# A change to a kernel

A Trainium2 kernel in raw Bass. Each change is traced through the code before it is run; then its result is given, and at the end why.

## The inputs

From the reference program:

~~~python
kernel_name = 'mk_adaln_d2_jaxref_r8_97fc39'
~~~

The reference program's inputs, by name, type and shape:

~~~text
L0_attn_x: float32 [4, 1024, 128]
L0_attn_norm1_g: float32 [128]
L0_attn_norm1_b: float32 [128]
L0_attn_qkv_w: float32 [384, 128]
L0_attn_proj_w: float32 [128, 128]
L0_attn_proj_b: float32 [128]
L0_attn_norm2_g: float32 [128]
L0_attn_norm2_b: float32 [128]
L0_attn_fc1_w: float32 [512, 128]
L0_attn_fc1_b: float32 [512]
L0_attn_fc2_w: float32 [128, 512]
L0_attn_fc2_b: float32 [128]
L0_ffn_shared_up: float32 [2, 64, 128]
L0_ffn_shared_down: float32 [2, 128, 64]
L0_ffn_routed_up: float32 [16, 64, 128]
L0_ffn_routed_down: float32 [16, 128, 64]
L0_ffn_router_w: float32 [16, 128]
L0_c: float32 [4, 128]
L0_wmod: float32 [128, 768]
L1_attn_ln_gamma: float32 [128]
L1_attn_ln_beta: float32 [128]
L1_attn_Wq: float32 [128, 1024]
L1_attn_Wk: float32 [128, 1024]
L1_attn_Wv: float32 [128, 1024]
L1_attn_Wo: float32 [1024, 128]
L1_ffn_gate_W: float32 [8, 128]
L1_ffn_w1_e: float32 [8, 128, 512]
L1_ffn_w3_e: float32 [8, 128, 512]
L1_ffn_w2_e: float32 [8, 512, 128]
L1_ffn_w1_s: float32 [8, 128, 64]
L1_ffn_w3_s: float32 [8, 128, 64]
L1_ffn_w2_s: float32 [8, 64, 128]
L1_c: float32 [4, 128]
L1_wmod: float32 [128, 768]
~~~

## The kernel

This version passes the check below. Parts that the changes do not touch are left out, as marked.

~~~python
from contextlib import ExitStack
import numpy as np
import concourse.bass as bass
from concourse import mybir
F32 = mybir.dt.float32
F32R = mybir.dt.float32r
BF16 = mybir.dt.bfloat16
ACT = mybir.ActivationFunctionType
ALU = mybir.AluOpType
AX = mybir.AxisListType
B, N, D = 4, 1024, 128
T = N // 128
HALF = 512
NHALF = N // HALF
TPH = T // NHALF
EPS_LN = 1e-5
EPS_ATTN = 1e-6
H0, DH0 = 16, 8
HID = 512
FC = HID // 128
E0, K0, SH0 = 16, 4, 2
CH0 = (E0 + SH0) // 2
H1, DH1 = 16, 64
PAIRS = H1 // 2
E1, K1N, F1 = 8, 2, 512
EX1 = E1 + 1
FCH = F1 // 128
UNITS = FCH * NHALF
WBUF = 2
NEXT = 3
RING = 4
DHIGH = 1
J_SCALE = 3
NSCALE = 4
NCHUNK = 8
MODS = 6
GW = 16
NAUX = 32
MROW = 96
KEXACT = MROW + 2
ST_AT, EXP_AT, PV_AT, COPIED_AT, NORM_AT, UNIT_AT, PLOW_AT = 1, 1, RING, 1, 1, 2, 1
MAX_TILES = [([], []), ([], []), ([], []), ([0], [1]), ([2], [3]), ([4], [5]), ([6], [7]), ([], [])]
C_IDENT, C_DIST, C_MASK, C_SLOPE = 0, 128, 256, 384
C_SELB = C_SLOPE + 3 * H1
C_SELD = C_SELB + (CH0 - 1) * 128
C_AUXQ = C_SELD + (EX1 + 1) * 128
C_END = C_AUXQ + N
def split12(x):
    x = x.astype(np.float32)
    c = (x * np.float32(4097)).astype(np.float32)
    hi = (c - (c - x)).astype(np.float32)
    return hi, (x - hi).astype(np.float32)
def cut8(x):
    return (x.astype(np.float32).view(np.uint32) & np.uint32(0xFFFF0000)).view(np.float32)
def constants():
    c = np.zeros((128, C_END), np.float32)
    i = np.arange(128)
    c[:, C_IDENT:C_IDENT + 128] = np.eye(128)
    c[:, C_DIST:C_DIST + 128] = -np.abs(i[:, None] - i[None, :])
    c[:, C_MASK:C_MASK + 128] = (i[:, None] // DH0) == (i[None, :] // DH0)
    slope = (np.float32(2.0) ** (np.float32(-8.0) / np.arange(H1, 0, -1).astype(np.float32))).astype(np.float32)
    s8 = slope * np.float32(DH1 ** 0.5)
    a = cut8(s8)
    m = cut8(s8 - a)
    for h in range(H1):
        c[:, C_SLOPE + 3 * h:C_SLOPE + 3 * h + 3] = [a[h], m[h], s8[h] - a[h] - m[h]]
    for k in range(CH0 - 1):
        for part in range(3):
            c[part * GW + 2 * k, C_SELB + 128 * k:C_SELB + 128 * k + 64] = 1
            c[part * GW + 2 * k + 1, C_SELB + 128 * k + 64:C_SELB + 128 * k + 128] = 1
    for e in range(EX1):
        for part in range(3):
            c[part * GW + e, C_SELD + 128 * e:C_SELD + 128 * e + 128] = 1
    for t in range(T):
        cols = slice(C_AUXQ + 128 * t, C_AUXQ + 128 * t + 128)
        c[64 + t, cols] = 1
        c[64 + T + t, cols] = 1
        c[64 + 2 * T + t, cols] = i
        c[64 + 3 * T + t, cols] = i
    aux = np.zeros((H1, NAUX, N), np.float32)
    j = np.arange(N)
    for t in range(T):
        d = t - j // 128
        base = (-np.sign(d) * (128 * d - j % 128)).astype(np.float32)
        for h in range(H1):
            aux[h, t], aux[h, T + t] = split12(s8[h] * base)
            aux[h, 2 * T + t], aux[h, 3 * T + t] = split12(-s8[h] * np.sign(d).astype(np.float32))
    return c, aux
LN_TAGS = ["a2", "b0", "c0", "c1", "d0"]
TR_TAGS = ["a1", "a2", "b0", "c1", "d0"]
BATCH_SEMS = (
    ["ln_moments", "ln_eps", "ln_rstd", "ln_norm", "modulated", "turned", "hT_dve", "hT_act",
     "x_in", "mod_in", "vec_copied", "next_in", "next_mod",
      "f_moments", "f_eps", "f_rstd", "f_h", "f_xn", "wfc2_scaled", "wdown_scaled", "wo_scaled"]
    + ["q0_mm", "k0_mm", "q0_min", "k0_min", "q0_exp", "k0_exp", "q0_done", "k0_done", "v0_copied",
       "kv_mm", "ks_mm", "kv_masked", "ks_masked", "num_mm", "den_mm", "den_eps", "den_inv", "o0_tok", "o0_turned", "o0_done", "o0_done_a",
       "proj_mm", "h_bias", "x1_done", "x1_bias", "fc1_mm", "fc1_act", "fc2_mm", "x1_scaled", "x_ready", "xa_done"]
    + [f"{t}_{n}" for t in ("rb", "rd") for n in ("mm", "sub", "exp", "steps", "lo", "turned", "rows")]
    + ["up_mm", "bcb_mm", "up_act", "up_gated", "downb_mm", "downb_end", "xb_done"]
    + ["o1_mm", "xc_done"]
    + ["w1_in0", "w1_in1", "gates_in", "silu_gated", "bcd_mm", "w1_mm", "w3_mm", "silu_done", "gu_done",
       "hT_high", "hT_low", "w_high", "w_low", "gu_high", "gu_low", "ydT_copied", "yd_turned",
       "downd_mm", "downd_end", "xd_done"]
    + ["wh_in0", "wh_in1", "aux_in0", "aux_in1", "v_mm", "v_high", "v_low", "p_high", "p_high_v", "p_low", "qk_mm", "q_hi", "k_hi", "k_aux",
       "k_dup", "k_lo", "q_dup", "q_lo", "max_mm", "max_red", "max_both", "m_hi", "m_mid", "m_row", "m_in",
       "st_mm", "exp_done", "pv_done", "o_copied", "s_copied", "s_inv", "o_norm"]
)
def network(nc, a):
    ctx = ExitStack()
    with ctx:
        def sb(name, shape, dt=F32):
            return ctx.enter_context(nc.sbuf_tensor(name, shape, dt))
        S = {n: ctx.enter_context(nc.semaphore(n)) for n in BATCH_SEMS}
        first, last = S[BATCH_SEMS[0]].num, S[BATCH_SEMS[-1]].num
        assert last - first == len(BATCH_SEMS) - 1
        G = {n: ctx.enter_context(nc.semaphore(n)) for n in
             ("weights_in", "modw_in", "consts_in", "c_silu", "mod_mm", "modT_mm", "mod_abs", "mod_sgn",
              "mod_pm", "mod_one", "mod_out", "modT_copied", "set_done", "pool_set", "batch_ended", "batch_open", "x_out", "passed")}
        wqkv0 = sb("wqkv0", [128, 3 * D])
        wproj = sb("wproj", [128, D])
        wfc1 = sb("wfc1", [128, HID])
        wfc2 = sb("wfc2", [128, FC, D])
        wup = sb("wup", [128, CH0, 128])
        wdown = sb("wdown", [128, CH0, D])
        wrout = sb("wrout", [128, E0])
        wgate = sb("wgate", [128, E1])
        wo = sb("wo", [128, PAIRS, D])
        vecs = sb("vecs", [128, 4 + FC + 2])
        biasb = sb("biasb", [128, 2, D])
        identf = sb("identf", [128, 128])
        identb = sb("identb", [128, 128], BF16)
        distb = sb("distb", [128, 128], BF16)
        mask = sb("mask", [128, 128])
        diagb = sb("diagb", [128, 3 * H1, 128], BF16)
        selb = sb("selb", [128, CH0 - 1, 128], BF16)
        seld = sb("seld", [128, EX1 + 1, 128], BF16)
        zerob = sb("zerob", [128, HALF], BF16)
        onecol = sb("onecol", [128, 1])
        halfneg = sb("halfneg", [128, T])
        modT = sb("modT", [128, 2 * MODS, B])
        modv = sb("modv", [128, 2 * MODS])
        modb = sb("modb", [128, 2 * MODS, D])
        x = sb("x", [128, T, D])
        xn = sb("xn", [128, T, D])
        h = sb("h", [128, T, D])
        hT = sb("hT", [128, N])
        A = sb("A", [128, 8, N])
        cT = sb("cT", [128, 2, B])
        cs = sb("cs", [128, 2, B])
        stats = sb("stats", [128, T, 6])
        mv = sb("mv", [128, T, 2])
        veps = sb("veps", [128, T])
        rstd = sb("rstd", [128, T])
        rmax = sb("rmax", [128, 3, T])
        rlog = sb("rlog", [128, T, GW])
        rexp = sb("rexp", [128, T, GW])
        prob = sb("prob", [128, 2, T, GW + 8])
        top8 = sb("top8", [128, T, 8])
        hit = sb("hit", [128, T, GW + 8])
        gate = sb("gate", [128, 3, T, GW])
        gparts = sb("gparts", [128, T, 3 * GW], BF16)
        grows = sb("grows", [128, N], BF16)
        whead = [sb(f"whead{s}", [128, 3 * DH1]) for s in range(2)]
        auxin = sb("auxin", [96, N])
        Ka = [sb(f"Ka{s}", [128, N], F32R) for s in range(2)]
        Kb = [sb(f"Kb{s}", [128, N], F32R) for s in range(2)]
        Qa = [sb(f"Qa{s}", [128, N], F32R) for s in range(2)]
        Qb = [sb(f"Qb{s}", [128, N], F32R) for s in range(2)]
        Vh = [sb(f"Vh{s}", [128, T, 128], F32R) for s in range(2)]
        Vl = [sb(f"Vl{s}", [128, T, 128], F32R) for s in range(2)]
        pfull = sb("pfull", [128, 2, N])
        R = sb("R", [128, RING + 2, N], F32R)
        opair = sb("opair", [128, N])
        spair = sb("spair", [128, N])
        small = opair[:, 0:256].rearrange("p (a b) -> p a b", b=128)
        mhalf = sb("mhalf", [128, NHALF, T])
        mneg = sb("mneg", [128, T])
        mparts = sb("mparts", [128, T, 2], BF16)
        wex = [sb(f"wex{i}", [128, 3 * F1]) for i in range(WBUF)]
        P = ctx.enter_context(nc.psum_tensor("P", [128, 8, HALF], F32))
        def tok_(t):
            return t.rearrange("p (t d) -> p t d", d=D)
        phigh = [R[:, i, :] for i in range(RING)]
        plow = [R[:, RING + i, :] for i in range(2)]
        rows_r = R[:, :, :].rearrange("p a b -> p (a b)")
        wh, wl = ([rows_r[:, (2 * j + i) * 3 * F1:(2 * j + i + 1) * 3 * F1] for i in range(WBUF)] for j in range(2))
        hTh, hTl = Kb[0], Qb[0]
        guh, gul = Kb[1], Qb[1]
        gatesb = [opair, spair]
        xnext, modnext = tok_(A[:, 5, :]), A[:, 6, 0:2 * D].rearrange("p (m d) -> p m d", d=D)
        pflat = pfull[:, :, :].rearrange("p a b -> p (a b)")
        wfc2s = pflat[:, 0:FC * D].rearrange("p (c d) -> p c d", d=D)
        wdowns = pflat[:, FC * D:(FC + CH0) * D].rearrange("p (c d) -> p c d", d=D)
        wos = xn
        silu, gsilu, gu = A[:, 0, :], A[:, 1, :], A[:, 2, :]
        def banks(i, n=2, rows=slice(0, 128)):
            return P[rows, i:i + n, :].rearrange("p a b -> p (a b)")
        def tiles(i):
            return P[:, i:i + 2, :].rearrange("p a (t d) -> p (a t) d", d=D)
        def half(t, i):
            return t[:, i * HALF:(i + 1) * HALF]
        def tok(t):
            return t.rearrange("p (t d) -> p t d", d=D)
        def over(v, shape):
            return v.unsqueeze(1).to_broadcast(shape)
        def col(v, n):
            return v.unsqueeze(2).to_broadcast([128, T, n])
        vpsum = P[:, 6, :].rearrange("p (t d) -> p t d", d=DH1)
        def wait_high(e, n, j):
            if j < DHIGH:
                e.wait_ge(S["p_high_v"], n * DHIGH + j + 1)
            else:
                e.wait_ge(S["p_high"], n * (T - DHIGH) + j - DHIGH + 1)
        def bank_t(i, t):
            return P[:, i + t // TPH, (t % TPH) * D:(t % TPH + 1) * D]
        def end_batch(e, b):
            e.drain().then_inc(G["batch_ended"], 1)
            v = e.snap(b + 2) if not isinstance(b, int) else b + 2
            e.wait_ge(G["batch_open"], v)
            e.sem_inc(G["passed"], 1)
        block = ctx.enter_context(nc.Block())
        NLOAD = 11
        NSET, NPOOL = 2, 10
        @block.sync
        def _(sp):
            sp.dma_start(cT[:, :, :], a["cT"]).then_inc(G["modw_in"], 16)
            sp.dma_start(modb[:, :, :].rearrange("p a b -> p (a b)"), a["wmod"]).then_inc(G["modw_in"], 16)
            def load_rows(b):
                sp.dma_start(A[:, 5, :].rearrange("p (t d) -> p t d", d=D), a["x"][b]).then_inc(S["next_in"], 16)
            def load_mods(b):
                sp.dma_start(modnext, a["modrows"].rearrange("b (m d) -> b m d", d=D)[b, 0:2].partition_broadcast(128)).then_inc(S["next_mod"], 16)
            load_rows(0)
            sp.dma_start(A[:, 0:5, :].rearrange("p a b -> p (a b)")[:, 0:C_END], a["consts"]).then_inc(G["consts_in"], 16)
            for dst, src in ((wqkv0[:, :], a["wqkv0"]), (wproj[:, :], a["wproj"]), (wfc1[:, :], a["wfc1"]),
                             (wfc2[:, :, :], a["wfc2"]), (wup[:, :, :], a["wup"]), (wdown[:, :, :], a["wdown"]),
# ... lines 236 to 244 left out
            def meet(v):
                sp.wait_ge(G["batch_ended"], v)
                sp.sem_inc(G["passed"], 1)
                sp.sem_clear(range(first, last + 1))
                sp.drain().then_inc(G["batch_open"], 1)
# ... lines 250 to 261 left out
                def load_head(g, s):
                    sp.dma_start(whead[s][:, :], a["whead"][g]).then_inc(S[f"wh_in{s}"], 16)
                def load_aux(g, s):
                    sp.dma_start(auxin[64:96, :], a["aux"][g]).then_inc(S[f"aux_in{s}"], 16)
# ... lines 266 to 308 left out
        def _(pool):
# ... lines 310 to 320 left out
            def front_root(r, nth):
                pool.wait_ge(S["f_eps"], 2 * r + nth)
                pool.tensor_tensor(rstd[:, 0:2], veps[:, 0:2], halfneg[:, 0:2], ALU.pow).then_inc(S["f_rstd"], 1)
# ... lines 324 to 332 left out
            with pool.Fori(0, B) as b:
                def scale(out, w, m, sem):
                    pool.tensor_tensor(out, w, over(modb[:, m, :], list(w.shape)), ALU.mult).then_inc(S[sem], 1)
# ... lines 336 to 338 left out
                def inverse_root(tag):
                    for i in range(NHALF):
                        ts = slice(i * TPH, (i + 1) * TPH)
                        pool.wait_ge(S["ln_eps"], NHALF * LN_TAGS.index(tag) + i + 1)
                        pool.tensor_tensor(rstd[:, ts], veps[:, ts], halfneg[:, ts], ALU.pow).then_inc(S["ln_rstd"], 1)
# ... lines 344 to 348 left out
                def apply_inverse(p, c):
                    pool.wait_ge(S["o_copied"], 2 * p + 2 + COPIED_AT)
                    pool.wait_ge(S["s_inv"], p * NCHUNK + (c + 1) * NCHUNK // NSCALE)
                    cols = slice(c * N // NSCALE, (c + 1) * N // NSCALE)
                    pool.tensor_tensor(A[:, p, cols], opair[:, cols], spair[:, cols], ALU.mult).then_inc(S["o_norm"], 1)
                def low_parts(p, has_last):
                    for j in range(2 * T):
                        k = 2 * T * p + j
                        wait_high(pool, 2 * p + j // T, j % T)
                        pool.wait_ge(S["pv_done"], k - 1 + PV_AT)
                        pool.tensor_tensor(plow[j % 2], pfull[:, j % 2, :], phigh[j % RING].bitcast(F32), ALU.subtract).then_inc(S["p_low"], 1)
                        if has_last and J_SCALE <= j < J_SCALE + NSCALE:
                            apply_inverse(p - 1, j - J_SCALE)
                pool.sem_inc(S["o_norm"], NORM_AT)
                low_parts(0, False)
# ... lines 364 to 368 left out
                def low_weights(n, q, m):
                    pool.wait_ge(S["w_high"], 3 * n + m + 1)
                    cols = slice(m * F1, (m + 1) * F1)
                    pool.tensor_tensor(wl[q][:, cols], wex[q][:, cols], wh[q][:, cols].bitcast(F32), ALU.subtract).then_inc(S["w_low"], 1)
                def expert(n, q, r=None):
                    for u in range(UNITS):
                        i = u % 2
                        if r is not None and u in (2, 6):
                            front_root(r, 1 if u == 2 else 2)
                        pool.wait_ge(S["silu_done"], n * UNITS + u + 1 + UNIT_AT)
                        if u == 0:
                            pool.wait_ge(S["gates_in"], n * NHALF + NHALF)
                        pool.wait_ge(S["gu_done"], n * UNITS + u - 1 + UNIT_AT)
                        pool.tensor_tensor(half(gsilu, i), half(silu, i), half(gatesb[q], i), ALU.mult).then_inc(S["silu_gated"], 1)
                        if NEXT < u <= NEXT + 3:
                            low_weights(n + 1, 1 - q, u - NEXT - 1)
# ... lines 385 to 393 left out
        def _(dve):
            tens = [128, T, D]
            cst = A[:, 0:5, :].rearrange("p a b -> p (a b)")
            def half_moments(tag, i, src):
                nth = NHALF * LN_TAGS.index(tag) + i
                for t in range(i * TPH, (i + 1) * TPH):
                    dve.bn_stats(stats[:, t, :], src[:, t, :]).then_inc(S["ln_moments"], 1)
                dve.wait_ge(S["ln_moments"], (2 * nth + 1) * TPH)
                for t in range(i * TPH, (i + 1) * TPH):
                    dve.bn_aggr(mv[:, t, :], stats[:, t, :]).then_inc(S["ln_moments"], 1)
                dve.wait_ge(S["ln_moments"], (2 * nth + 2) * TPH)
                ts = slice(i * TPH, (i + 1) * TPH)
                dve.tensor_scalar(veps[:, ts], mv[:, ts, 1], EPS_LN, None, ALU.add).then_inc(S["ln_eps"], 1)
            def half_norm(tag, i, src, dst):
                dve.wait_ge(S["ln_rstd"], NHALF * LN_TAGS.index(tag) + i + 1)
                for t in range(i * TPH, (i + 1) * TPH):
                    dve.tensor_scalar(dst[:, t, :], src[:, t, :], mv[:, t, 0:1], rstd[:, t:t + 1],
                                      ALU.subtract, ALU.mult).then_inc(S["ln_norm"], 1)
            def residual(dst, bank, src, i, sem):
                ts = slice(i * TPH, (i + 1) * TPH)
                dve.tensor_tensor(dst[:, ts, :], P[:, bank + i, :].rearrange("p (t d) -> p t d", d=D), src[:, ts, :], ALU.add).then_inc(S[sem], 1)
                dve.wait_ge(S[sem], i + 1)
            def hT_half(tag, bank, scale, bias):
                dve.wait_ge(S["turned"], NHALF * TR_TAGS.index(tag) + 1)
                dve.tensor_scalar(half(hT, 0), P[:, bank, :], scale, bias, ALU.mult, ALU.add).then_inc(S["hT_dve"], 1)
# ... lines 419 to 452 left out
                dve.tensor_tensor(lo, r1, mid, ALU.subtract).then_inc(S[f"{tag}_lo"], 1)
                dve.wait_ge(S[f"{tag}_turned"], 1)
                dve.tensor_copy(grows[0:3 * GW, :], P[0:3 * GW, bank2, :].bitcast(BF16)).then_inc(S[f"{tag}_rows"], 1)
            def moments(src, r, nth):
                dve.sem_inc(G["passed"], 1)
                for i in range(2):
                    dve.bn_stats(stats[:, i, :], src[:, 2 * r + i, :]).then_inc(S["f_moments"], 1)
                dve.wait_ge(S["f_moments"], 8 * r + 4 * nth - 2)
                dve.sem_inc(G["passed"], 1)
                for i in range(2):
                    dve.bn_aggr(mv[:, i, :], stats[:, i, :]).then_inc(S["f_moments"], 1)
                dve.wait_ge(S["f_moments"], 8 * r + 4 * nth)
                dve.tensor_scalar(veps[:, 0:2], mv[:, 0:2, 1], EPS_LN, None, ALU.add).then_inc(S["f_eps"], 1)
            def scaled(dst, src, r, nth, sem):
                dve.wait_ge(S["f_rstd"], 2 * r + nth)
                for i in range(2):
                    dve.tensor_scalar(dst[:, 2 * r + i, :], src[:, 2 * r + i, :], mv[:, i, 0:1], rstd[:, i:i + 1],
                                      ALU.subtract, ALU.mult).then_inc(S[sem], 1)
            def front(r, part):
                if part == 0:
                    dve.wait_ge(S["next_in"], 16)
                    moments(xnext, r, 1)
                elif part == 1:
                    scaled(h, xnext, r, 1, "f_h")
                    dve.wait_ge(S["next_mod"], 16)
                    for step, (m, op) in enumerate(((1, ALU.mult), (0, ALU.add))):
                        dve.wait_ge(S["f_h"], 6 * r + 2 * step + 2)
                        for i in range(2):
                            hi_ = h[:, 2 * r + i, :]
                            dve.tensor_tensor(hi_, hi_, modnext[:, m, :], op).then_inc(S["f_h"], 1)
                elif part == 2:
                    dve.wait_ge(S["f_h"], 6 * r + 6)
                    moments(h, r, 2)
                else:
                    scaled(xn, h, r, 2, "f_xn")
            def first_moments(src, nth):
                for t in range(T):
                    dve.bn_stats(stats[:, t, :], src[:, t, :]).then_inc(S["f_moments"], 1)
                dve.wait_ge(S["f_moments"], (2 * nth - 1) * T)
                for t in range(T):
                    dve.bn_aggr(mv[:, t, :], stats[:, t, :]).then_inc(S["f_moments"], 1)
                dve.wait_ge(S["f_moments"], 2 * nth * T)
                dve.tensor_scalar(veps[:, :], mv[:, :, 1], EPS_LN, None, ALU.add).then_inc(S["f_eps"], 1)
            def first_norm(dst, src, nth, sem):
                dve.wait_ge(S["f_rstd"], nth)
                for t in range(T):
                    dve.tensor_scalar(dst[:, t, :], src[:, t, :], mv[:, t, 0:1], rstd[:, t:t + 1],
                                      ALU.subtract, ALU.mult).then_inc(S[sem], 1)
            dve.wait_ge(S["next_in"], 16)
            first_moments(xnext, 1)
            rows = A[0:B, 6:8, :].rearrange("p a b -> p (a b)")[:, 0:2 * MODS * D]
            dve.wait_ge(G["mod_mm"], 1)
            dve.tensor_copy(rows, P[0:B, 0:3, :].rearrange("p a b -> p (a b)")).then_inc(G["mod_abs"], 1)
            dve.wait_ge(G["mod_abs"], 1)
            r3 = rows.rearrange("p (m d) -> p m d", d=D)
            gs = r3[:, 2::3, :]
            tmp = h[0:B, 0:4, :]
            sg = xn[0:B, 0:4, :]
            dve.scalar_tensor_tensor(tmp, gs, -1.0, gs, ALU.mult, ALU.max).then_inc(G["mod_abs"], 1)
            dve.tensor_scalar(sg, gs, 0.0, 2.0, ALU.is_ge, ALU.mult).then_inc(G["mod_abs"], 1)
            dve.wait_ge(G["mod_abs"], 3)
            dve.tensor_scalar(tmp, tmp, 0.25, None, ALU.max).then_inc(G["mod_sgn"], 1)
            dve.tensor_scalar(sg, sg, -1.0, None, ALU.add).then_inc(G["mod_sgn"], 1)
            dve.wait_ge(G["mod_sgn"], 2)
            dve.tensor_tensor(gs, tmp, sg, ALU.mult)
            dve.tensor_scalar(r3[:, 1::3, :], r3[:, 1::3, :], 1.0, None, ALU.add).then_inc(G["mod_one"], 1)
            dve.wait_ge(G["consts_in"], 16)
            dve.tensor_copy(identf[:, :], cst[:, C_IDENT:C_IDENT + 128])
            dve.tensor_copy(identb[:, :], cst[:, C_IDENT:C_IDENT + 128])
            dve.tensor_copy(distb[:, :], cst[:, C_DIST:C_DIST + 128])
            dve.tensor_copy(mask[:, :], cst[:, C_MASK:C_MASK + 128])
            dve.tensor_copy(selb[:, :, :].rearrange("p a b -> p (a b)"), cst[:, C_SELB:C_SELD])
            dve.tensor_copy(seld[:, :, :].rearrange("p a b -> p (a b)"), cst[:, C_SELD:C_AUXQ])
            for s in range(2):
                dve.tensor_copy(Qa[s][64:96, :], cst[64:96, C_AUXQ:C_END])
                dve.tensor_scalar(Ka[s][96:128, :], cst[96:128, C_AUXQ:C_END], 0.0, 1.0, ALU.mult, ALU.add)\
                    .then_inc(G["set_done"], 1)
            dve.wait_ge(G["modT_mm"], 1)
            dve.tensor_copy(modT[:, :, :], P[:, 3, 0:2 * MODS * B].rearrange("p (m b) -> p m b", b=B)).then_inc(G["modT_copied"], 1)
            dve.wait_ge(G["modT_copied"], 1)
            gT = modT[:, 2::3, :]
            tmpT, sgT = rlog[:, 0:4, 0:B], rexp[:, 0:4, 0:B]
            dve.scalar_tensor_tensor(tmpT, gT, -1.0, gT, ALU.mult, ALU.max).then_inc(G["modT_copied"], 1)
            dve.tensor_scalar(sgT, gT, 0.0, 2.0, ALU.is_ge, ALU.mult).then_inc(G["modT_copied"], 1)
            dve.wait_ge(G["modT_copied"], 3)
            dve.tensor_scalar(tmpT, tmpT, 0.25, None, ALU.max).then_inc(G["modT_copied"], 1)
            dve.tensor_scalar(sgT, sgT, -1.0, None, ALU.add).then_inc(G["modT_copied"], 1)
            dve.wait_ge(G["modT_copied"], 5)
            dve.tensor_tensor(gT, tmpT, sgT, ALU.mult).then_inc(G["modT_copied"], 1)
            dve.tensor_scalar(modT[:, 1::3, :], modT[:, 1::3, :], 1.0, None, ALU.add).then_inc(G["modT_copied"], 1)
            dve.wait_ge(G["modT_copied"], 7)
            first_norm(h, xnext, 1, "f_h")
            dve.wait_ge(S["next_mod"], 16)
            for step, (m, op) in enumerate(((1, ALU.mult), (0, ALU.add))):
                dve.wait_ge(S["f_h"], T + step)
                dve.tensor_tensor(h[:, :, :], h[:, :, :], over(modnext[:, m, :], tens), op).then_inc(S["f_h"], 1)
            dve.wait_ge(S["f_h"], T + 2)
            first_moments(h, 2)
            first_norm(xn, h, 2, "f_xn")
            end_batch(dve, -1)
            with dve.Fori(0, B) as b:
                dve.tensor_copy(modv[:, :], modT[:, :, b]).then_inc(S["vec_copied"], 1)
                dve.wait_ge(S["vec_copied"], 1)
                hT_half("a1", 0, vecs[:, 0:1], vecs[:, 1:2])
                kpsum = P[:, 2:6, :].rearrange("p a (t c) -> p (a t) c", c=2 * D)
                dve.wait_ge(S["k0_mm"], T)
                dve.tensor_scalar(tok(A[:, 2, :]), kpsum[:, :, 0:D], 0.0, None, ALU.min).then_inc(S["k0_min"], 1)
                dve.tensor_copy(tok(A[:, 4, :]), kpsum[:, :, D:2 * D]).then_inc(S["v0_copied"], 1)
                dve.wait_ge(S["k0_exp"], 1)
                dve.scalar_tensor_tensor(tok(A[:, 2, :]), kpsum[:, :, 0:D], 0.0, tok(A[:, 3, :]), ALU.max, ALU.add).then_inc(S["k0_done"], 1)
                dve.wait_ge(S["q0_mm"], 2)
                dve.tensor_scalar(A[:, 0, :], banks(0), 0.0, None, ALU.min).then_inc(S["q0_min"], 1)
                dve.wait_ge(S["q0_exp"], 1)
                dve.scalar_tensor_tensor(A[:, 0, :], banks(0), 0.0, A[:, 1, :], ALU.max, ALU.add).then_inc(S["q0_done"], 1)
                dve.wait_ge(S["ks_mm"], 1)
                by_head = mask[:, :].rearrange("p (h e) -> p h e", e=DH0)[:, :, 0]
                dve.tensor_scalar(small[:, 1, 0:H0], by_head, P[:, 7, 0:1], None, ALU.mult).then_inc(S["ks_masked"], 1)
                dve.wait_ge(S["kv_mm"], 1)
                dve.tensor_tensor(small[:, 0, :], P[:, 6, 0:D], mask[:, :], ALU.mult).then_inc(S["kv_masked"], 1)
                dve.tensor_tensor(h[:, :, :], h[:, :, :], over(biasb[:, 0, :], tens), ALU.add).then_inc(S["h_bias"], 1)
                dve.wait_ge(S["den_mm"], 1)
                dve.tensor_scalar(A[:, 1, 0:T * H0], P[:, 2, 0:T * H0], EPS_ATTN, None, ALU.add).then_inc(S["den_eps"], 1)
                dve.wait_ge(S["den_eps"], 1)
                dve.reciprocal(A[:, 3, 0:T * H0], A[:, 1, 0:T * H0]).then_inc(S["den_inv"], 1)
                dve.wait_ge(S["den_inv"], 1)
                for i in range(NHALF):
                    dve.wait_ge(S["num_mm"], (i + 1) * TPH)
                    z = A[:, 3, i * TPH * H0:(i + 1) * TPH * H0].unsqueeze(2).to_broadcast([128, TPH * H0, DH0])
                    dve.tensor_tensor(half(A[:, 5, :], i).rearrange("p (h e) -> p h e", e=DH0),
                                      P[:, i, :].rearrange("p (h e) -> p h e", e=DH0), z, ALU.mult).then_inc(S["o0_tok"], 1)
                dve.wait_ge(S["o0_turned"], 1)
                dve.tensor_copy(half(A[:, 7, :], 0), P[:, 6, :]).then_inc(S["o0_done"], 1)
                x1 = tok(A[:, 6, :])
                dve.wait_ge(S["h_bias"], 1)
                for i in range(NHALF):
                    dve.wait_ge(S["proj_mm"], (i + 1) * TPH)
                    residual(x1, 4, h, i, "x1_done")
                    half_moments("a2", i, x1)
                for i in range(NHALF):
                    half_norm("a2", i, x1, xn)
                hT_half("a2", 0, vecs[:, 2:3], vecs[:, 3:4])
                dve.tensor_tensor(tok(A[:, 7, :]), tok(A[:, 6, :]), over(biasb[:, 1, :], tens), ALU.add).then_inc(S["x1_bias"], 1)
                dve.wait_ge(S["x1_bias"], 1)
                dve.wait_ge(S["mod_in"], 16)
                dve.tensor_tensor(tok(A[:, 7, :]), tok(A[:, 7, :]), over(modb[:, 2, :], tens), ALU.mult).then_inc(S["x1_scaled"], 1)
                dve.wait_ge(S["x1_scaled"], 1)
                dve.wait_ge(S["x_in"], 16)
                dve.tensor_tensor(x[:, :, :], x[:, :, :], tok(A[:, 7, :]), ALU.add).then_inc(S["x_ready"], 1)
                dve.wait_ge(S["x_ready"], 1)
                for i in range(NHALF):
                    dve.wait_ge(S["fc2_mm"], (i + 1) * TPH)
                    residual(x, 4, x, i, "xa_done")
                    half_moments("b0", i, x)
                for i in range(NHALF):
                    half_norm("b0", i, x, xn)
                hT_half("b0", 6, modv[:, 4:5], modv[:, 3:4])
                router("rb", E0, K0, 7, 7, 0, 1.0)
                for u in range(NHALF, CH0 * NHALF):
                    dve.wait_ge(S["up_act"], u + 1)
                    dve.wait_ge(S["bcb_mm"], u - NHALF + 1)
                    if u - NHALF >= 4:
                        dve.wait_ge(S["downb_mm"], u - 4 + 1)
                    ga_ = A[:, 2 + (u % 4) // 2, (u % 2) * HALF:(u % 2 + 1) * HALF]
                    ac_ = A[:, (u % 4) // 2, (u % 2) * HALF:(u % 2 + 1) * HALF]
                    dve.tensor_tensor(ga_, P[:, 5 + u % 2, :], ac_, ALU.mult).then_inc(S["up_gated"], 1)
                for i in range(NHALF):
                    dve.wait_ge(S["downb_end"], i + 1)
                    residual(x, 0, x, i, "xb_done")
                    half_moments("c0", i, x)
                for i in range(NHALF):
                    half_norm("c0", i, x, xn)
                    ts = slice(i * TPH, (i + 1) * TPH)
                    part = [128, TPH, D]
                    dve.wait_ge(S["ln_norm"], LN_TAGS.index("c0") * T + (i + 1) * TPH)
                    dve.tensor_tensor(h[:, ts, :], xn[:, ts, :], over(modb[:, MODS + 1, :], part), ALU.mult).then_inc(S["modulated"], 1)
                    dve.wait_ge(S["modulated"], 2 * i + 1)
                    dve.tensor_tensor(h[:, ts, :], h[:, ts, :], over(modb[:, MODS, :], part), ALU.add).then_inc(S["modulated"], 1)
                    dve.wait_ge(S["modulated"], 2 * i + 2)
                    half_moments("c1", i, h)
                for i in range(NHALF):
                    half_norm("c1", i, h, xn)
                hT_half("c1", 6, vecs[:, 4 + FC:5 + FC], vecs[:, 5 + FC:6 + FC])
                def invert(p, c):
                    if c == 0:
                        dve.wait_ge(S["s_copied"], 2 * p + 2 + COPIED_AT)
                    cols = slice(c * N // NCHUNK, (c + 1) * N // NCHUNK)
                    dve.reciprocal(spair[:, cols], spair[:, cols]).then_inc(S["s_inv"], 1)
                def prep(s, n, done=None):
                    def high(j):
                        if not (isinstance(n, int) and n == 0):
                            k = T * (n - 1) + j
                            dve.wait_ge(S["exp_done"], k + 1 + EXP_AT)
                            dve.wait_ge(S["pv_done"], k + 1 - RING + PV_AT)
                            dve.tensor_copy(phigh[j], pfull[:, j % 2, :]).then_inc(S["p_high_v"], 1)
                    high(0)
                    dve.wait_ge(S["pv_done"], PV_AT if isinstance(n, int) and n == 0 else T * (n - 1) + PV_AT)
                    dve.wait_ge(S["st_mm"], T * (n - 1) + ST_AT if not (isinstance(n, int) and n == 0) else ST_AT)
                    dve.wait_ge(S[f"aux_in{s}"], 8 * (n - s) + 16)
                    dve.tensor_copy(Ka[s][64:96, :], auxin[64:96, :]).then_inc(S["k_aux"], 1)
                    if done is not None:
                        for c in range(1):
                            invert(done, c)
                    for j in range(1, DHIGH):
                        high(j)
                    dve.wait_ge(S["v_high"], n + 1)
                    dve.tensor_tensor(Vl[s][:, :, 64 * s:64 * s + 64], vpsum, Vh[s][:, :, 64 * s:64 * s + 64].bitcast(F32), ALU.subtract).then_inc(S["v_low"], 1)
                    if done is not None:
                        for c in range(1, 5):
                            invert(done, c)
                    dve.wait_ge(S["q_hi"], n + 1)
                    dve.tensor_tensor(Qb[s][0:64, :], banks(6, 2, slice(0, 64)), Qa[s][0:64, :].bitcast(F32), ALU.subtract).then_inc(S["q_lo"], 1)
                    dve.wait_ge(S["k_hi"], n + 1)
                    dve.tensor_tensor(Kb[s][64:128, :], banks(6, 2, slice(64, 128)), Ka[s][0:64, :].bitcast(F32), ALU.subtract).then_inc(S["k_lo"], 1)
                    dve.tensor_copy(Qb[s][64:128, :], Qa[s][0:64, :].bitcast(F32)).then_inc(S["q_dup"], 1)
                    dve.tensor_copy(Kb[s][0:64, :], Ka[s][0:64, :].bitcast(F32)).then_inc(S["k_dup"], 1)
                    for t in range(T):
                        for i in range(NHALF):
                            dve.wait_ge(S["max_mm"], (n * T + t) * NHALF + i + 1)
                            dve.tensor_reduce(mhalf[:, i, t:t + 1], P[:, 6 + i, :], AX.X, ALU.max, negate=True).then_inc(S["max_red"], 1)
                        if done is not None and t % 2 == 1 and t // 2 < NCHUNK - 5:
                            invert(done, 5 + t // 2)
                    dve.wait_ge(S["max_red"], (n + 1) * T * NHALF)
                    dve.tensor_tensor(mneg[:, :], mhalf[:, 0, :], mhalf[:, 1, :], ALU.min).then_inc(S["max_both"], 1)
                    dve.wait_ge(S["max_both"], n + 1)
                    dve.tensor_copy(mparts[:, :, 0], mneg[:, :]).then_inc(S["m_hi"], 1)
                    dve.wait_ge(S["m_hi"], n + 1)
                    dve.tensor_tensor(mparts[:, :, 1], mneg[:, :], mparts[:, :, 0], ALU.subtract).then_inc(S["m_mid"], 1)
                def sums(s, p):
                    dve.wait_ge(S["pv_done"], (2 * p + s + 1) * T + PV_AT)
                    dve.wait_ge(S["o_norm"], p * NSCALE + NORM_AT)
                    dve.tensor_copy(spair[64 * s:64 * s + 64, :], banks(4, 2, slice(64 - 64 * s, 128 - 64 * s))).then_inc(S["s_copied"], 1)
                dve.sem_inc(S["s_copied"], COPIED_AT)
                prep(0, 0)
                prep(1, 1)
                sums(0, 0)
                with dve.Fori(0, PAIRS - 1) as p:
                    prep(0, 2 * p + 2)
                    sums(1, p)
                    prep(1, 2 * p + 3, p)
                    sums(0, p + 1)
                for j in range(DHIGH):
                    k = T * (H1 - 1) + j
                    dve.wait_ge(S["exp_done"], k + 1 + EXP_AT)
                    dve.wait_ge(S["pv_done"], k + 1 - RING + PV_AT)
                    dve.tensor_copy(phigh[j], pfull[:, j % 2, :]).then_inc(S["p_high_v"], 1)
                sums(1, PAIRS - 1)
                for c in range(NCHUNK):
                    invert(PAIRS - 1, c)
                for i in range(NHALF):
                    dve.wait_ge(S["o1_mm"], (i + 1) * TPH)
                    residual(x, 0, x, i, "xc_done")
                    half_moments("d0", i, x)
                for i in range(NHALF):
                    half_norm("d0", i, x, xn)
                hT_half("d0", 6, modv[:, MODS + 4:MODS + 5], modv[:, MODS + 3:MODS + 4])
                dve.memset(gate[:, 0, :, E1:E1 + 1], 0.5 / E1)
                router("rd", E1, K1N, 2, 3, 1, 0.5)
                def low_unit(c, i):
                    dve.wait_ge(S["gu_high"], c + 1)
                    dve.wait_ge(S["downd_mm"], c - 1 + UNIT_AT)
                    dve.tensor_tensor(half(gul, i), half(gu, i), half(guh, i).bitcast(F32), ALU.subtract).then_inc(S["gu_low"], 1)
                def expert(n, r=None, parts=()):
                    for u in range(UNITS):
                        c, i = n * UNITS + u, u % 2
                        for at, part in parts:
                            if at == u:
                                front(r, part)
                        if not (isinstance(c, int) and c == 0):
                            low_unit(c - 1, 1 - i)
                        dve.wait_ge(S["w3_mm"], c + 1)
                        dve.wait_ge(S["silu_gated"], c + 1 + UNIT_AT)
                        dve.wait_ge(S["gu_low"], c - 1 + UNIT_AT)
                        dve.tensor_tensor(half(gu, i), P[:, 4 + i, :], half(gsilu, i), ALU.mult).then_inc(S["gu_done"], 1)
                dve.wait_ge(S["hT_high"], 1)
                dve.tensor_tensor(hTl[:, :], hT[:, :], hTh[:, :].bitcast(F32), ALU.subtract).then_inc(S["hT_low"], 1)
                dve.sem_inc(S["gu_done"], UNIT_AT)
                dve.sem_inc(S["gu_low"], UNIT_AT)
                expert(0)
                with dve.Fori(0, (EX1 - 1) // 2) as r:
                    expert(2 * r + 1, r, ((1, 0), (3, 1), (5, 2)))
                    expert(2 * r + 2, r, ((1, 3),))
                low_unit(EX1 * UNITS - 1, 1)
                dve.wait_ge(S["downd_end"], NHALF)
                dve.tensor_scalar(A[:, 3, :], banks(0), modv[:, MODS + 5:MODS + 6], None, ALU.mult).then_inc(S["ydT_copied"], 1)
                dve.wait_ge(S["yd_turned"], 1)
                dve.tensor_tensor(x[:, :, :], tiles(2), x[:, :, :], ALU.add).then_inc(S["xd_done"], 1)
                end_batch(dve, b)
        @block.scalar
        def _(act):
            act.wait_ge(G["modw_in"], 32)
            act.activation(cs[:, :, :], cT[:, :, :], ACT.Silu).then_inc(G["c_silu"], 1)
            act.wait_ge(G["weights_in"], 16 * NLOAD)
            def hT_half(tag, bank, scale, bias):
                act.wait_ge(S["vec_copied"], 1)
                act.wait_ge(S["turned"], NHALF * TR_TAGS.index(tag) + 2)
                act.activation(half(hT, 1), P[:, bank + 1, :], ACT.Identity, bias=bias, scale=scale).then_inc(S["hT_act"], 1)
            act.wait_ge(G["set_done"], NSET)
            act.wait_ge(G["pool_set"], NPOOL)
            end_batch(act, -1)
            with act.Fori(0, B) as b:
                hT_half("a1", 0, vecs[:, 0:1], vecs[:, 1:2])
                act.wait_ge(S["k0_min"], 1)
                act.activation(A[:, 3, :], A[:, 2, :], ACT.Exp).then_inc(S["k0_exp"], 1)
                act.wait_ge(S["q0_min"], 1)
                act.activation(A[:, 1, :], A[:, 0, :], ACT.Exp).then_inc(S["q0_exp"], 1)
                act.wait_ge(S["o0_turned"], 2)
                act.activation(half(A[:, 7, :], 1), P[:, 7, :], ACT.Copy).then_inc(S["o0_done_a"], 1)
                hT_half("a2", 0, vecs[:, 2:3], vecs[:, 3:4])
                for u in range(FC * NHALF):
                    c, i = u // NHALF, u % NHALF
                    act.wait_ge(S["fc1_mm"], u + 1)
                    act.activation(half(A[:, c, :], i), P[:, 2 + u % 2, :], ACT.Gelu, bias=vecs[:, 4 + c:5 + c]).then_inc(S["fc1_act"], 1)
                hT_half("b0", 6, modv[:, 4:5], modv[:, 3:4])
                act.wait_ge(S["rb_sub"], 1)
                act.activation(rexp[:, :, 0:E0], rlog[:, :, 0:E0], ACT.Exp).then_inc(S["rb_exp"], 1)
                for u in range(CH0 * NHALF):
                    act.wait_ge(S["up_mm"], u + 1)
                    if u >= 4:
                        if u - 4 < NHALF:
                            act.wait_ge(S["downb_mm"], u - 4 + 1)
                        else:
                            act.wait_ge(S["up_gated"], u - 4 - NHALF + 1)
                    act.activation(A[:, (u % 4) // 2, (u % 2) * HALF:(u % 2 + 1) * HALF], P[:, 2 + u % 3, :], ACT.Gelu).then_inc(S["up_act"], 1)
                hT_half("c1", 6, vecs[:, 4 + FC:5 + FC], vecs[:, 5 + FC:6 + FC])
                def values(s, n):
                    act.wait_ge(S["st_mm"], ST_AT if isinstance(n, int) and n == 0 else T * (n - 1) + ST_AT)
                    act.wait_ge(S["v_mm"], n + 1)
                    act.wait_ge(S["pv_done"], PV_AT if isinstance(n, int) and n == 0 else T * (n - 1) + PV_AT)
                    act.activation(Vh[s][:, :, 64 * s:64 * s + 64], vpsum, ACT.Copy).then_inc(S["v_high"], 1)
                def high_parts(s, n):
                    act.wait_ge(S["qk_mm"], n + 1)
                    act.activation(Qa[s][0:64, :], banks(6, 2, slice(0, 64)), ACT.Copy).then_inc(S["q_hi"], 1)
                    act.activation(Ka[s][0:64, :], banks(6, 2, slice(64, 128)), ACT.Copy).then_inc(S["k_hi"], 1)
                def maxima(s, n):
                    act.wait_ge(S["m_row"], n + 1)
                    act.activation(Qa[s][MROW:MROW + 2, :], banks(6, 2, slice(0, 2)), ACT.Copy).then_inc(S["m_in"], 1)
                def exps(k, j, between=None):
                    act.wait_ge(S["st_mm"], k + 1 + ST_AT)
                    act.wait_ge(S["p_low"], k - 1 + PLOW_AT if not (isinstance(k, int) and k == 0) else PLOW_AT)
                    act.activation(pfull[:, j % 2, :], banks(2 * (j % 2)), ACT.Exp, scale=DH1 ** -0.5).then_inc(S["exp_done"], 1)
                    if between:
                        between()
                    if j % T >= DHIGH:
                        act.wait_ge(S["pv_done"], k + 1 - RING + PV_AT)
                        act.wait_ge(S["exp_done"], k + 1 + EXP_AT)
                        act.activation(phigh[j % RING], pfull[:, j % 2, :], ACT.Copy).then_inc(S["p_high"], 1)
                def outputs(s, p):
                    act.wait_ge(S["pv_done"], (2 * p + s + 1) * T + PV_AT)
                    act.wait_ge(S["o_norm"], p * NSCALE + NORM_AT)
                    act.activation(opair[64 * s:64 * s + 64, :], banks(4, 2, slice(64 * s, 64 * s + 64)), ACT.Copy).then_inc(S["o_copied"], 1)
                def pair(p, is_last):
                    for j in range(2 * T):
                        s, n = j // T, 2 * p + 1 + j // T
                        ahead = not (is_last and s == 1)
                        if ahead and j % T == T - 1:
                            maxima(1 - s, n)
                        if is_last and j == 2 * T - 1:
                            outputs(s, p)
                        elif j % T == T - 1:
                            exps(2 * T * p + j + 1, j + 1, lambda s=s: outputs(s, p))
                        elif j % T == 0 and ahead:
                            exps(2 * T * p + j + 1, j + 1, lambda s=s, n=n: values(1 - s, n))
                        elif j % T == 1 and ahead:
                            exps(2 * T * p + j + 1, j + 1, lambda s=s, n=n: high_parts(1 - s, n))
                        else:
                            exps(2 * T * p + j + 1, j + 1)
                act.sem_inc(S["exp_done"], EXP_AT)
                act.sem_inc(S["o_copied"], COPIED_AT)
                act.wait_ge(S["hT_act"], TR_TAGS.index("c1") + 1)
                values(0, 0)
                high_parts(0, 0)
                maxima(0, 0)
                exps(0, 0)
                with act.Fori(0, PAIRS - 1) as p:
                    pair(p, False)
                pair(PAIRS - 1, True)
                hT_half("d0", 6, modv[:, MODS + 4:MODS + 5], modv[:, MODS + 3:MODS + 4])
                act.wait_ge(S["rd_sub"], 1)
                act.activation(rexp[:, :, 0:E1], rlog[:, :, 0:E1], ACT.Exp).then_inc(S["rd_exp"], 1)
                act.wait_ge(S["hT_dve"], len(TR_TAGS))
                act.wait_ge(S["hT_act"], len(TR_TAGS))
                act.activation(hTh[:, :], hT[:, :], ACT.Copy).then_inc(S["hT_high"], 1)
                def high_weights(n, q, m, loads):
                    act.wait_ge(S[f"w1_in{q}"], loads)
                    cols = slice(m * F1, (m + 1) * F1)
                    act.activation(wh[q][:, cols], wex[q][:, cols], ACT.Copy).then_inc(S["w_high"], 1)
                def gates(n, q):
                    for i in range(NHALF):
                        act.wait_ge(S["bcd_mm"], n * NHALF + i + 1)
                        act.activation(half(gatesb[q], i), P[:, 6 + i, :], ACT.Copy).then_inc(S["gates_in"], 1)
                def high_unit(c, i):
                    act.wait_ge(S["gu_done"], c + 1 + UNIT_AT)
                    act.wait_ge(S["downd_mm"], c - 1 + UNIT_AT)
                    act.activation(half(guh, i), half(gu, i), ACT.Copy).then_inc(S["gu_high"], 1)
                def expert(n, q, loads):
                    for u in range(UNITS):
                        c, i = n * UNITS + u, u % 2
                        act.wait_ge(S["w1_mm"], c + 1)
                        act.wait_ge(S["silu_gated"], c - 1 + UNIT_AT)
                        act.activation(half(silu, i), P[:, 2 + i, :], ACT.Silu).then_inc(S["silu_done"], 1)
                        if NEXT <= u < NEXT + 3:
                            high_weights(n + 1, 1 - q, u - NEXT, loads)
                        if not (isinstance(c, int) and c == 0):
                            high_unit(c - 1, 1 - i)
                        if u == UNITS - 2:
                            gates(n + 1, 1 - q)
# ... lines 859 to 884 left out
            def turn(tag, bank):
                for t in range(T):
                    if tag in LN_TAGS:
                        pe.wait_ge(S["ln_norm"], LN_TAGS.index(tag) * T + t + 1)
                    tr = pe.transpose(bank_t(bank, t), xn[:, t, :], identf[:, :])
                    if t % TPH == TPH - 1:
                        tr.then_inc(S["turned"], 1)
                pe.wait_ge(S["hT_dve"], TR_TAGS.index(tag) + 1)
                pe.wait_ge(S["hT_act"], TR_TAGS.index(tag) + 1)
            def tile(t_, t):
                return t_[:, t * 128:(t + 1) * 128]
            def route(tag, n, w, bank):
                for t in range(T):
                    mm = pe.matmul(P[:, bank, t * n:(t + 1) * n], tile(hT, t), w, start=True, stop=True)
                mm.then_inc(S[f"{tag}_mm"], 1)
            def turn_gates(tag, bank):
                pe.wait_ge(S[f"{tag}_lo"], 1)
                rows = P[0:3 * GW, bank, :].bitcast(BF16)
                for t in range(T):
                    tr = pe.transpose(rows[:, t * 128:(t + 1) * 128], gparts[:, t, :], identb[:, :])
                tr.then_inc(S[f"{tag}_turned"], 1)
            def zero(bank):
                pe.matmul(P[:, bank, :], zerob[:, 0:128], zerob[:, :], start=True, stop=False)
            def close(bank):
                return pe.matmul(P[:, bank, :], zerob[:, 0:128], zerob[:, :], start=False, stop=True)
# ... lines 910 to 959 left out
                def up(u):
                    if u >= 3:
                        pe.wait_ge(S["up_act"], u - 2)
                    pe.matmul(P[:, 2 + u % 3, :], wup[:, u // NHALF, :], half(hT, u % 2), start=True, stop=True).then_inc(S["up_mm"], 1)
                def spread(u):
                    if u - NHALF >= 2:
                        pe.wait_ge(S["up_gated"], u - NHALF - 1)
                    pe.matmul(P[:, 5 + u % 2, :], selb[:, u // NHALF - 1, :], half(grows, u % 2), start=True, stop=True).then_inc(S["bcb_mm"], 1)
                def down(u):
                    if u < NHALF:
                        pe.wait_ge(S["up_act"], u + 1)
                    else:
                        pe.wait_ge(S["up_gated"], u - NHALF + 1)
                    f = A[:, (0 if u < NHALF else 2) + (u % 4) // 2, (u % 2) * HALF:(u % 2 + 1) * HALF]
                    for t in range(TPH):
                        mm = pe.matmul(bank_t(0, u % 2 * TPH + t), tile(f, t), wdowns[:, u // NHALF, :],
                                       start=False, stop=False)
                    mm.then_inc(S["downb_mm"], 1)
# ... lines 978 to 994 left out
                def project_v(s, n):
                    pe.wait_ge(S[f"wh_in{s}"], 8 * (n - s) + 16)
                    if not isinstance(n, int) or n > 0:
                        pe.wait_ge(S["m_in"], n)
                    for t in range(T):
                        mm = pe.matmul(P[:, 6, t * DH1:(t + 1) * DH1], tile(hT, t), whead[s][:, 2 * DH1:3 * DH1], start=True, stop=True)
                    mm.then_inc(S["v_mm"], 1)
                def project_qk(s, n):
                    pe.wait_ge(S["v_low"], n + 1)
                    for i in range(NHALF):
                        mm = pe.matmul(P[:, 6 + i, :], whead[s][:, 0:2 * DH1], half(hT, i), start=True, stop=True)
                    mm.then_inc(S["qk_mm"], 1)
                def near(out, n, parts, stop):
                    for part in range(parts):
                        mm = pe.matmul(out, distb[:, :], diagb[:, 3 * n + part, :], start=False, stop=(stop and part == parts - 1))
                    return mm
                def max_tile(s, n, t):
                    if t == 0:
                        pe.wait_ge(S["k_aux"], n + 1)
                        pe.wait_ge(S["k_lo"], n + 1)
                    for i in range(NHALF):
                        if t > 0:
                            pe.wait_ge(S["max_red"], (n * T + t) * NHALF + i - 1)
                        mine = i == t // TPH
                        mm = pe.matmul(P[:, 6 + i, :], tile(Qa[s][0:MROW, :], t), half(Ka[s][0:MROW, :], i), start=True, stop=not mine)
                        if mine:
                            mm = near(P[:, 6 + i, (t % TPH) * 128:(t % TPH + 1) * 128], n, 1, True)
                        mm.then_inc(S["max_mm"], 1)
                def turn_max(n):
                    pe.wait_ge(S["m_mid"], n + 1)
                    for t in range(T):
                        mm = pe.matmul(P[0:2, 6 + t // TPH, (t % TPH) * 128:(t % TPH + 1) * 128], mparts[:, t, :], identb[:, :], start=True, stop=True)
                    mm.then_inc(S["m_row"], 1)
# ... lines 1028 to 1040 left out
                def weigh_high(k, j, s, n):
                    wait_high(pe, n, j)
                    if j == 0:
                        pe.wait_ge(S["v_low"], n + 1)
                        pe.wait_ge(S["o_copied"], n + COPIED_AT)
                        pe.wait_ge(S["s_copied"], n + COPIED_AT)
                    for v, starts in ((Vh[s], j == 0), (Vl[s], False)):
                        for i in range(NHALF):
                            pe.matmul(P[:, 4 + i, :], v[:, j, :], half(phigh[j % RING], i), start=starts, stop=False)
                def weigh_low(k, j, s):
                    pe.wait_ge(S["p_low"], k + 1 + PLOW_AT)
                    for i in range(NHALF):
                        mm = pe.matmul(P[:, 4 + i, :], Vh[s][:, j, :], half(plow[j % 2], i), start=False, stop=(j == T - 1))
                    mm.then_inc(S["pv_done"], 1)
# ... lines 1055 to 1104 left out
                def spread_gate(n):
                    for i in range(NHALF):
                        if not isinstance(n, int) or n > 0:
                            pe.wait_ge(S["gates_in"], n * NHALF - NHALF + i + 1)
                        pe.matmul(P[:, 6 + i, :], seld[:, n, :], half(grows, i), start=True, stop=True).then_inc(S["bcd_mm"], 1)
                def parts(out, q, lo, high, low, starts, stops):
                    cols = slice(lo, lo + 128)
                    pe.matmul(out, wh[q][:, cols], high, start=starts, stop=False)
                    pe.matmul(out, wl[q][:, cols], high, start=False, stop=False)
                    return pe.matmul(out, wh[q][:, cols], low, start=False, stop=stops)
                def down_unit(c, q, u):
                    i = u % 2
                    pe.wait_ge(S["gu_low"], c + 1 + UNIT_AT)
                    parts(P[:, i, :], q, 2 * F1 + u // NHALF * 128, half(guh, i), half(gul, i), False, False).then_inc(S["downd_mm"], 1)
# ... lines 1119 to 1148 left out
def kernel(**inputs):
# ... lines 1150 to 1155 left out
    def heads(w):
        return w.reshape(D, H1, DH1).transpose(1, 0, 2)
# ... lines 1158 to 1181 left out
    a = {n: nc.dram_tensor(f"in_{n}", v.shape, F32, kind="ExternalInput").ap() for n, v in arrays.items()}
    a["out"] = nc.dram_tensor("out_x", [B, 128, T, D], F32, kind="ExternalOutput").ap()
    a["modrows"] = nc.dram_tensor("modrows", [B, 2 * MODS * D], F32).ap()
# ... lines 1185 to 1188 left out
~~~

## The check

Each version is built for the chip and then run in the instruction-level simulator with its race detector on. The run must end, and the outputs must be finite and agree with the reference within bounds. A version can fail by a data race, a semaphore race, a deadlock, NaN or inf, wrong values, a read of memory that it has not written, or a refusal by the build. The simulator fills memory that was never written with NaN and refuses most reads of bytes that still belong to an earlier tile. The race detector takes semaphore waits and drains, with what follows from them, as order. Queue order serves between TensorE's matmuls and transposes, except in the row-tile case below; on another engine it does not order a compute instruction's write after an earlier compute instruction's read, whatever the distance. It also counts as data races, when nothing orders them, two engines on one PSUM bank and 32-partition quadrant, reads included; two matmuls from different row tiles of one tiling mode into one bank and quadrant; and two Pool instructions in which different Q7 cores both read or both write the same 16 partitions, the cores being counted from each operand's start partition. A wait on an engine's compute instruction covers its earlier compute instructions. Most reads of SBUF or PSUM bytes last written under another tensor's name are refused, padding included.

## Change 1, to the kernel above

~~~diff
--- before.py
+++ after.py
@@ -30,7 +30,7 @@
 NEXT = 3
 RING = 4
 DHIGH = 1
-J_SCALE = 3
+J_SCALE = 5
 NSCALE = 4
 NCHUNK = 8
 MODS = 6
~~~

### Trace

1. The single hunk sets `J_SCALE` from 3 to 5. It touches `low_parts` on Pool: `if has_last and J_SCALE <= j < J_SCALE + NSCALE` now fires at j = 5, 6, 7, 8 instead of 3, 4, 5, 6. The call moved is `apply_inverse(p - 1, j - J_SCALE)`, with opair, spair, A[:, p-1] and semaphores `o_copied`, `s_inv`, `o_norm`. Shapes and slices stay the same.

2. Are all four chunks still issued? `for j in range(2 * T)` runs to 15, so c = 0..3 at j = 5..8. The count per pair stays NSCALE = 4, and the columns are c*256..(c+1)*256. Nothing is lost.

3. Inputs of the moved operation: it waits `o_copied >= 2*(p-1)+2+1` and `s_inv >= (p-1)*8 + (c+1)*2`. For p = 1, that is o_copied >= 3 and s_inv >= 2, 4, 6, 8. Both ACT halves and the inversions are covered by waits regardless of j, so no race comes from reading later.

4. Who overwrites opair and spair next? ACT `outputs(0, p)` and DVE `sums(0, p)` both hold `wait_ge(S["o_norm"], p * NSCALE + NORM_AT)`. For p = 1 the value is 5. The overwrite is guarded; the question becomes whether 5 can be reached.

5. `o_norm` by hand: `pool.sem_inc(S["o_norm"], NORM_AT)` gives 1. `low_parts(0, False)` adds none. In `low_parts` for p = 1, j = 5, 6, 7 bring it to 2, 3, 4. The fifth comes only after Pool passes the j = 8 head of the loop: `wait_high(pool, 2 * p + j // T, j % T)` is wait_high(pool, 3, 0).

6. With DHIGH = 1 and j = 0, `wait_high` takes its first branch: `p_high_v >= 3*1 + 0 + 1` = 4. The printed increments of `p_high_v` are DVE's, in `high` inside `prep` and the loop after the Fori.

7. DVE's order: prep(0, 0) makes none, since n is the int 0. prep(1, 1) makes number 1 (k = 0). sums(0, 0) needs pv_done 12 and o_norm 1, which is available. Fori p = 0: prep(0, 2) makes number 2 (k = 8), then sums(1, 0) needs o_norm 1. prep(1, 3, 0) makes number 3 (k = 16) and does the eight inversions. Then comes sums(0, 1). Number 4 (k = 24) is made by prep(0, 4), in the next trip, after sums(0, 1).

8. sums(0, 1) waits pv_done >= (2+0+1)*8+4 = 28 and `o_norm >= 1 * 4 + 1` = 5. So DVE stands at o_norm >= 5 with the value at most 4. Pool's j = 8 stands at p_high_v >= 4 with the value 3. Each holds what the other wants.

9. Could ACT supply the copy instead? In `exps`, the `p_high` copy runs only `if j % T >= DHIGH`; k = 24 has j % T = 0, so it does not. ACT's callback after exp k = 24 is `outputs(0, 1)`, which also waits o_norm >= 5, so ACT stops too. PE `weigh_high` for k = 24 calls `wait_high(pe, n, j)` for the same count 4, so TensorE cannot proceed with that head's PV.

10. Before the change: the four chunks ended at j = 6. Pool's wait there was wait_high(pool, 2, 6), satisfied by `p_high` from ACT at k = 22. `o_norm` reached 5 before anything needed k = 24. The limit is therefore last chunk at j <= 7, meaning J_SCALE <= 4; 5 exceeds it by one.

11. Is `low_parts(1, True)` really run? The Pool lines after `low_parts(0, False)` are left out, as is part of `pair`'s counterpart on PE. The `has_last` argument and the `p - 1` index leave the loop over later pairs as its use, and nothing printed gives o_norm another source within pair 1. If the call were absent, the passing version could not meet o_norm >= 5 through this path.

12. Races before that point: up to j = 7 of pair 1, the moved operations only use waited values. plow is written by Pool after `pv_done >= k - 1 + 4`, unchanged. No earlier fault appears, and no data timing can avoid the cycle.

13. Weighing: the cycle DVE sums(0, 1) → o_norm 5 → Pool j = 8 → p_high_v 4 → DVE prep(0, 4) is closed on every schedule, in the first batch. The forecast is a deadlock, with no race or wrong value met earlier.

Verdict before the run: it deadlocks (chance of passing: 2 in 100).

### Result

The version deadlocked.

~~~text
DeadlockException: Deadlock detected!
simulate(): machine quiescent with 7 timeline(s) still parked — deadlock:
  Core 0: DVE waits for PL, PL waits for DVE.
  The program has branches, so an instruction said to be still to come may never run.
  Core 0: DVE is stuck at I-1527 (TensorCopy, kernel.py:683): o_norm (Sem226) is 4 and must be >= 5. PL I-274 (EventSemaphore, just before kernel.py:359) adds 1 on each pass of its loop, and PL is stuck in that loop at I-435; 8 more instructions would add to it.
  Core 0: PL is stuck at I-435 (RegisterAlu, just before kernel.py:359): p_high_v (Sem203) is 3 and must be >= 4. DVE I-1178 (TensorCopy, kernel.py:646) adds 1 on each pass of its loop, and DVE is stuck in that loop at I-1527; 3 more instructions would add to it.
  Core 0: PE is stuck at I-3451 (EventSemaphore, just before kernel.py:1049): p_high_v (Sem203) is 3 and must be >= 4. DVE I-1178 (TensorCopy, kernel.py:646) adds 1 on each pass of its loop, and DVE is stuck in that loop at I-1527; 3 more instructions would add to it.
  Core 0: ACT is stuck at I-2166 (Activation, kernel.py:802): o_norm (Sem226) is 4 and must be >= 5. PL I-274 (EventSemaphore, just before kernel.py:359) adds 1 on each pass of its loop, and PL is stuck in that loop at I-435; 8 more instructions would add to it.
  Core 0: SP is stuck at I-117 (EventSemaphore, just before kernel.py:265): k_aux (Sem208) is 4 and must be >= 5. DVE I-1129 (TensorCopy, kernel.py:651) adds 1 on each pass of its loop, and DVE is stuck in that loop at I-1527; 3 more instructions would add to it.
~~~

## Trying a fix

Steps 5 to 10 found it: DVE's `sums` holds at `o_norm` 4 of 5, Pool's j = 8 at `p_high_v` 3 of 4. The fourth chunk must come by j = 7; `J_SCALE = 4` does that, still later than the original 3, with one chunk per step.

~~~diff
--- before.py
+++ after.py
@@ -31,5 +31,5 @@
 RING = 4
 DHIGH = 1
-J_SCALE = 5
+J_SCALE = 4
 NSCALE = 4
 NCHUNK = 8
~~~

The chunks now fall at j = 4 to 7. At j = 7 of pair 1 Pool waits for k = 23, whose high part comes from ACT's `p_high`, so `o_norm` reaches 5 without k = 24. The chunk and column counts are unchanged, and every read and overwrite keeps its waits. The remaining risk is a hidden dependence in left-out Pool or TensorE lines on where the chunks stand; since they come only one step later than in the passing version, that is small. Chance of passing: 95 in 100.

The patched version passed the check.

The pass confirms that `J_SCALE = 4` ends the cycle and that no race, wrong value or second fault lay behind it in the simulator; the patched version was not run on a chip. The patch cures the fault and adds no wait. It gives up one of the two steps of delay that the change asked for. Keeping the start at j = 5 with four chunks ended by j = 7 would put two chunks in one step, which no run tested.

## Why change 1 failed

The rule, from the code and the message: an increment must not stand, in its engine's order, behind a wait that can be met only after another engine has passed its own wait on that increment. Before the change the last chunk came at j = 6, ahead of Pool's wait for the next head's first copy. A chip would hang too, since the Trainium skill on debugging hangs names unsatisfiable semaphore waits as a usual cause.

The trace in hindsight. The forecast was right, by the right cause. Steps 5 to 8 decided it, and step 9 also foresaw where ACT and PE stop. Step 11 rested on left-out Pool lines for the later `low_parts` calls; the result settles that doubt, because Pool did stop in that loop with `o_norm` at 4. The bound in step 10, `J_SCALE <= 4`, is now run on both sides: the failing version with 5 deadlocked, and the patched version with 4 passed.

To carry over. When a change moves work later in one engine's order, list the waits the work now stands behind, and check that no engine must first pass a wait on that work's own semaphore before it can meet them.
